# A change to a kernel

A Trainium2 kernel in raw Bass. Each change is traced through the code before it is run; then its result is given, and at the end why.

## The inputs

The reference program's inputs, by name, type and shape:

~~~text
x: float32 [625, 768]
src: int32 [20625]
dst: int32 [20625]
L0_gnn_W: float32 [768, 768]
L0_gnn_b: float32 [768]
L0_ffn_norm1_w: float32 [768]
L0_ffn_norm3_w: float32 [768]
L0_ffn_gate_w: float32 [8, 768]
L0_ffn_w1: float32 [8, 1024, 768]
L0_ffn_b1: float32 [8, 1024]
L0_ffn_w2: float32 [8, 768, 1024]
L0_ffn_b2: float32 [8, 768]
L0_ffn_w3: float32 [8, 1024, 768]
L0_ffn_b3: float32 [8, 1024]
L0_ffn_fc1_w: float32 [2048, 768]
L0_ffn_fc1_b: float32 [2048]
L0_ffn_fc2_w: float32 [768, 2048]
L0_ffn_fc2_b: float32 [768]
L1_gnn_W_fc: float32 [64, 64]
L1_gnn_attn_l: float32 [12, 64]
L1_gnn_attn_r: float32 [12, 64]
L1_gnn_W_res: float32 [64, 64]
L1_ffn_norm_w: float32 [768]
L1_ffn_router_w: float32 [8, 768]
L1_ffn_gate_w: float32 [8, 1536, 768]
L1_ffn_up_w: float32 [8, 1536, 768]
L1_ffn_down_w: float32 [8, 768, 1536]
~~~

## The kernel

This version passes the check below. Parts that the changes do not touch are left out, as marked.

~~~python
import concourse.bass as bass
from concourse import mybir
from contextlib import ExitStack
F32 = mybir.dt.float32
F16 = mybir.dt.float16
BF16 = mybir.dt.bfloat16
I32 = mybir.dt.int32
ALU = mybir.AluOpType
ACT = mybir.ActivationFunctionType
AX = mybir.AxisListType
T, D, H = 625, 768, 12
HD = D // H
# ... lines 13 to 15 left out
P, NT = 125, 5
KC = D // 128
# ... lines 18 to 24 left out
RING = 4
WS = 64.0
NEG = -1e30
BANK = 512
# ... lines 29 to 36 stand in the diff
        self.wide = D * (3 if gated else 2)
        self.cols = self.wide + (2 if bias else 0)
        self.raw = [sem(f"{name}_unit_loaded{r}") for r in range(RING)]
        self.hi = sem(f"{name}_unit_high")
# ... lines 41 to 54 left out
def bass_gnn_moe_stack(nc, x, src, dst, gnn_w, vecs, gate0, gate1, units0, units_s, units1,
                       bias_out, w_heads, attn_lr, out):
    ctx = ExitStack()
    with ctx:
        def sb(name, shape, dt=F32):
            return ctx.enter_context(nc.sbuf_tensor(name, shape, dt))
        def sem(name):
            return ctx.enter_context(nc.semaphore(name))
# ... lines 63 to 69 left out
        big = sb("big", [128, 7500])
        ext = sb("ext", [128, 6500])
# ... lines 72 to 74 left out
        wh = sb("wh", [128, RING, 3 * D], F16)
        wl = sb("wl", [128, RING, 3 * D], F16)
        ident = sb("ident", [128, 128])
# ... lines 78 to 100 left out
        cols = sb("cols", [P, 12, NT])
        a12 = sb("a12", [P, 2, NT, H + 1])
        region = lambda t, a, n: t[:, a:a + n]
        xf = xfb[:, :, 0:D]
        ft = xfb[:, :, :].rearrange("p t (h e) -> p t h e", h=H)
        tD = region(big, 0, KC * T).rearrange("p (c n) -> p c n", c=KC)
# ... lines 107 to 113 stand in the diff
        xTl = region(big, 3840, 768).bitcast(F16).rearrange("p (c n) -> p c n", c=KC)
        sbuf = region(big, 4608, 512).rearrange("p (s n) -> p s n", s=2)
        tbuf = region(big, 5120, 512).rearrange("p (s n) -> p s n", s=2)
        hh = region(big, 5632, 256).bitcast(F16).rearrange("p (s n) -> p s n", s=2)
        hl = region(big, 5888, 256).bitcast(F16).rearrange("p (s n) -> p s n", s=2)
# ... lines 119 to 124 stand in the diff
        relu2 = wh[0:P, :, :].rearrange("p a n -> p (a n)").bitcast(F32)[:, 0:NT * T]\
            .rearrange("p (s n) -> p s n", s=NT)
        wl32 = wl[:, :, :].rearrange("p a n -> p (a n)").bitcast(F32)
        junk = wl32[0:P, 0:T]
        wheads = wl32[:, 640:896]
        alr = ext[0:P, 0:2 * D].rearrange("p (a n) -> p a n", a=2)
        prod = ext[0:P, 1536:1536 + 2 * D].rearrange("p (a n) -> p a n", a=2)
        rows = ext[0:P, 0:6 * D].rearrange("p (s k n) -> p s k n", s=2, k=3)
        raw = [raw01[:, 0, :], raw01[:, 1, :], region(ext, 0, 3 * D + 2), region(ext, 2400, 3 * D + 2)]
        iota16 = sb("iota16", [P, T], F16)
        ps = ctx.enter_context(nc.psum_tensor("ps", [128, 8 * BANK], F32))
        def bank(b, n=1):
# ... lines 137 to 142 stand in the diff
        s_edge = sem("s_edge")
        s_wg = sem("s_wg")
        s_vec = [sem(f"s_vec{i}") for i in range(2)]
        s_small = sem("s_small")
        s_zero = sem("s_zero")
# ... lines 148 to 157 left out
        s_rowsok = sem("s_rowsok")
        s_tp = sem("s_tp")
        s_tpe = sem("s_tpe")
        s_hmm = sem("s_hmm")
# ... lines 162 to 176 stand in the diff
        s_lg = sem("s_lg")
        s_lge = sem("s_lge")
        s_lx = sem("s_lx")
# ... lines 180 to 206 left out
        s_tpa = sem("s_tpa")
# ... lines 208 to 226 left out
        def ffn_sync(sp, ph, n_pass, routed):
# ... lines 228 to 232 left out
            def load(i, e, u):
# ... lines 234 to 238 left out
                sp.dma_start(raw[u % RING][:, 0:ph.cols], unit).then_inc(ph.raw[u % RING], 16)
# ... lines 240 to 246 left out
        def ffn_pool(pool, ph, n_pass):
# ... lines 248 to 253 left out
            with pool.Fori(0, n_pass) as i:
# ... lines 255 to 261 left out
                pool.sem_inc(ph.yfree, 1)
        def ffn_scalar(act, ph, n_pass):
            half = ph.n // 2
            def high(i, u):
                g = i * ph.ic + u
                act.wait_ge(ph.raw[u % RING], i * (16 * ph.ic // RING) + 16 * (u // RING) + 16)
                act.wait_ge(ph.down, g + 1)
                if ph.bias:
                    nc.scalar.activation(bsm[:, u % RING, 0:1], raw[u % RING][:, ph.wide:ph.wide + 1], ACT.Copy)
                nc.scalar.activation(wh[:, u % RING, 0:ph.wide], raw[u % RING][:, 0:ph.wide], ACT.Copy,
                                     scale=WS).then_inc(ph.hi, 1)
            def x_high(i):
                for k in range(3):
                    act.wait_ge(ph.xt, i * 3 + k + 1)
                    src_ = bank(6 + k % 2).rearrange("p (c n) -> p c n", c=2)[:, :, 0:ph.n]
                    nc.scalar.activation(xTh[:, 2 * k:2 * k + 2, 0:ph.n], src_, ACT.Copy).then_inc(ph.xhi, 1)
# ... lines 278 to 280 left out
            with act.Fori(0, n_pass) as i:
                for u in range(ph.ic):
# ... lines 283 to 291 left out
                    nc.scalar.activation(sbuf[:, u % 2, 0:ph.n], a, ACT.Silu, bias=bias,
                                         scale=1.0 / WS).then_inc(ph.silu, 1)
# ... lines 294 to 296 left out
                nc.scalar.activation(yrows[0:half, 0, :], ps[0:half, 0:D], ACT.Copy,
                                     scale=1.0 / WS).then_inc(ph.ya, 1)
        def ffn_vector(dve, ph, n_pass):
            half = ph.n // 2
            def low(i, u):
                g = i * ph.ic + u
                dve.wait_ge(ph.hi, g + 1 + RING)
                if ph.bias and ph.gated:
                    nc.vector.tensor_scalar(bsm[:, u % RING, 1:2], raw[u % RING][:, ph.wide + 1:ph.wide + 2],
                                            WS, None, ALU.mult)
                nc.vector.scalar_tensor_tensor(
                    out=wl[:, u % RING, 0:ph.wide], in0=raw[u % RING][:, 0:ph.wide], scalar=WS,
                    in1=wh[:, u % RING, 0:ph.wide], op0=ALU.mult, op1=ALU.subtract).then_inc(ph.lo, 1)
            def x_low(i):
                for k in range(3):
                    dve.wait_ge(ph.xhi, i * 3 + k + 1)
                    src_ = bank(6 + k % 2).rearrange("p (c n) -> p c n", c=2)[:, :, 0:ph.n]
                    nc.vector.tensor_tensor(xTl[:, 2 * k:2 * k + 2, 0:ph.n], src_,
                                            xTh[:, 2 * k:2 * k + 2, 0:ph.n], ALU.subtract).then_inc(ph.xlo, 1)
# ... lines 316 to 318 left out
            with dve.Fori(0, n_pass) as i:
                for u in range(ph.ic):
# ... lines 321 to 323 left out
                    s_ = sbuf[:, u % 2, 0:ph.n]
                    h_, l_ = hh[:, u % 2, 0:ph.n], hl[:, u % 2, 0:ph.n]
                    if ph.gated:
                        gate = bank(4 + u % 2)[:, 256:256 + ph.n]
                        t_ = tbuf[:, u % 2, 0:ph.n]
                        if ph.bias:
                            dve.wait_ge(ph.lo, g + 1 + RING)
                            nc.vector.scalar_tensor_tensor(out=t_, in0=gate, scalar=bsm[:, u % RING, 1:2],
                                                           in1=s_, op0=ALU.add, op1=ALU.mult).then_inc(ph.hseq, 1)
                        else:
                            nc.vector.tensor_tensor(t_, gate, s_, ALU.mult).then_inc(ph.hseq, 1)
                        dve.wait_ge(ph.hseq, g * 2 + 1)
                        nc.vector.tensor_scalar(h_, t_, 1.0 / WS, None, ALU.mult).then_inc(ph.hseq, 1)
                        dve.wait_ge(ph.hseq, g * 2 + 2)
                        nc.vector.scalar_tensor_tensor(out=l_, in0=t_, scalar=1.0 / WS, in1=h_, op0=ALU.mult,
                                                       op1=ALU.subtract).then_inc(ph.h, 1)
                    else:
                        nc.vector.tensor_copy(h_, s_).then_inc(ph.hseq, 1)
                        dve.wait_ge(ph.hseq, g + 1)
                        nc.vector.tensor_tensor(l_, s_, h_, ALU.subtract).then_inc(ph.h, 1)
# ... lines 344 to 346 left out
                nc.vector.tensor_scalar(yrows[0:half, 1, :], ps[0:half, 2 * BANK:2 * BANK + D], 1.0 / WS, None,
                                        ALU.mult).then_inc(ph.yv, 1)
        def ffn_tensor(pe, ph, n_pass):
# ... lines 350 to 356 left out
            def rows_transposed(k, wait):
                if wait is not None:
# ... lines 359 to 407 left out
        def head_cols(rows_, j, q, width=HD):
            c = j * (2 * width) + width * q
            return rows_[:, c:c + width] if isinstance(c, int) else rows_[:, bass.ds(c, width)]
        def lagged(op, j, m, lag, first):
            if m >= lag:
                op(j, m - lag)
            elif not first:
                op(j - 1, m - lag + 10)
        @block.sync
        def _(sp):
# ... lines 418 to 426 left out
            sp.wait_ge(s_const, C_ZERO)
            sp.dma_start(x_slots.rearrange("(t p) d -> p t d", p=128),
                         raw01[:, 0:1, 0:D].to_broadcast([128, NTAB * B // 128, D])).then_inc(s_zero, 16)
            sp.dma_start(x_shared.rearrange("(t p) d -> p t d", p=GS // 2),
                         raw01[0:GS // 2, 0:1, 0:D].to_broadcast([GS // 2, 2 * NG + 2, D])).then_inc(s_zero, 16)
            sp.dma_start(y_slots[NE * B:NPMAX * B, :].rearrange("(t p) d -> p t d", p=128),
                         raw01[:, 0:1, 0:D].to_broadcast([128, (NPMAX - NE) * B // 128, D])).then_inc(s_zero, 16)
            sp.wait_ge(s_zero, 48)
# ... lines 435 to 438 left out
            sp.wait_ge(s_rowsok, R_XF0)
            sp.dma_start(x_shared[0:T, :].rearrange("(t p) d -> p t d", p=P), xf[:, :, :]).then_inc(s_lx, 16)
# ... lines 441 to 456 left out
        def _(pool):
            for ph in (ph_s, ph_0, ph_1):
                pool.sem_inc(ph.hi, RING)
                pool.sem_inc(ph.lo, RING)
                pool.sem_inc(ph.down, RING)
                pool.sem_inc(ph.h, 2)
                pool.sem_inc(ph.ya, 1)
                pool.sem_inc(ph.yv, 1)
# ... lines 465 to 472 stand in the diff
            nc.gpsimd.iota(iota16[:, :], pattern=[[1, T]], base=0, channel_multiplier=0,
                           allow_small_or_imprecise_dtypes=True).then_inc(s_const, 1)
            nc.gpsimd.memset(raw01[:, 0, 0:D], 0.0).then_inc(s_const, 1)
            nc.gpsimd.memset(ident[:, :], 0.0).then_inc(s_const, 1)
            nc.gpsimd.memset(ones[:, :], 1.0).then_inc(s_const, 1)
            pool.wait_ge(s_const, 4)
            nc.gpsimd.affine_select(out=ident[:, :], in_=ident[:, :], compare_op=ALU.not_equal, fill=1.0, base=0,
                                    pattern=[[-1, 128]], channel_multiplier=1).then_inc(s_const, 1)
            nc.gpsimd.affine_select(out=tri[:, :], in_=ones[0:P, 0:P], compare_op=ALU.is_gt, fill=0.0, base=0,
                                    pattern=[[1, P]], channel_multiplier=-1).then_inc(s_const, 1)
            for k, (base, step) in enumerate(((0, 1), (0, B), ((NE - 1) * B, -B))):
                nc.gpsimd.iota(cst8[:, k, :, :], pattern=[[0, NT], [step, NE]], base=base, channel_multiplier=0,
                               allow_small_or_imprecise_dtypes=True).then_inc(s_const, 1)
            nc.gpsimd.iota(tabf[:, 0, :, :], pattern=[[1, NTAB], [0, NE]], base=-NE, channel_multiplier=0,
                           allow_small_or_imprecise_dtypes=True).then_inc(s_const, 1)
            nc.gpsimd.iota(tab1[:, 0, :], pattern=[[1, NTAB + 1]], base=0, channel_multiplier=0,
                           allow_small_or_imprecise_dtypes=True).then_inc(s_const, 1)
            def scatter(layer):
                pool.wait_ge(s_slot, layer + 1)
                pool.wait_ge(s_zero, 48)
                for k in range(2):
                    for t in range(NT):
                        pool.indirect_dma_start(
                            out=x_slots, out_offset=bass.IndirectOffsetOnAxis(ap=slots_i[:, k, t:t + 1], axis=0),
                            in_=xf[:, t, :], in_offset=None).then_inc(s_scat, 16)
                pool.wait_ge(s_scat, (layer + 1) * 16 * 2 * NT)
            def gather(layer):
                for t in range(NT):
                    s = t % 2
                    if t >= 2 or layer:
                        pool.wait_ge(s_add, layer * NT + t - 1 if t >= 2 else NT)
                    for k in range(2):
                        pool.indirect_dma_start(
                            out=rows[:, s, k, :], out_offset=None, in_=y_slots,
                            in_offset=bass.IndirectOffsetOnAxis(ap=slots_i[:, k, t:t + 1], axis=0)
                        ).then_inc(s_gat[s], 16)
# ... lines 509 to 514 stand in the diff
            fence(pool, F_ROUTE0)
            ffn_pool(pool, ph_s, NG)
            fence(pool, F_SHARED)
            ffn_pool(pool, ph_0, passes(pool))
# ... lines 519 to 521 left out
            with pool.Fori(0, H * NT // 10) as j:
                for m in range(10):
                    n = j * 10 + m
                    pool.wait_ge(s_ge, n + 1 + NT)
                    nc.gpsimd.tensor_tensor(prob[:, m % 5, :], prob[:, m % 5, :], cds[:, m % 5, :],
                                            ALU.mult).then_inc(s_pc, 1)
# ... lines 528 to 534 left out
        def _(act):
# ... lines 536 to 546 left out
            def transposed_out():
                for c in range(1, KC, 2):
                    act.wait_ge(s_tp, KC * (count["tpa"] // 3) + c + 1)
                    nc.scalar.activation(tD[:, c, :].rearrange("p (t n) -> p t n", t=NT),
                                         tiles5(bank(6, 2), 128), ACT.Copy).then_inc(s_tpa, 1)
                    count["tpa"] += 1
# ... lines 553 to 562 left out
            for i in range(NT):
                act.wait_ge(s_cT, i + 1)
                nc.scalar.activation(cds[:, i, :].rearrange("p (k n) -> p k n", k=NT),
                                     tiles5(bank(4 + 2 * (i % 2), 2), P), ACT.Copy).then_inc(s_cda, 1)
            root()
            fence(act, F_GRAPH)
# ... lines 569 to 596 stand in the diff
                act.wait_ge(s_lge, count_route[0] + 1)
                nc.scalar.activation(sm[:, 1, :, :], sm[:, 0, :, :], ACT.Exp).then_inc(s_sel, 1)
                count_route[0] += 1
            count_route = [0]
# ... lines 601 to 616 left out
            def clamp(j, m):
# ... lines 618 to 623 left out
                ab = ps[0:P, q * 1024:q * 1024 + T]
                nc.scalar.activation(relu1[:, m % 5, :], ab, ACT.Relu, scale=-1.0,
                                     bias=cols[:, 2 + q, m % 5:m % 5 + 1])
                nc.scalar.activation(relu2[:, m % 5, :], ab, ACT.Relu, scale=-0.2,
                                     bias=cols[:, 4 + q, m % 5:m % 5 + 1]).then_inc(s_r, 1)
# ... lines 629 to 642 stand in the diff
                    lagged(odd_out, j, m, 4, first)
                    lagged(gexp, j, m, 2, first)
                    clamp(j, m)
            gat_turn(0, True)
            with act.Fori(1, H // 2) as j:
# ... lines 648 to 661 left out
        def _(dve):
# ... lines 663 to 675 left out
            def layernorm():
# ... lines 677 to 683 left out
                nc.vector.tensor_scalar(rs[:, 0, :], mv[:, :, 1], 1e-5, None, ALU.add).then_inc(s_var, 1)
# ... lines 685 to 689 left out
            def rmsnorm(eps, v, n_vec):
                nc.vector.tensor_scalar(rs[:, 2, :], rs[:, 3, :], 1.0, None, ALU.mult).then_inc(s_var, 1)
# ... lines 692 to 700 left out
                ins.then_inc(s_rowsok, 1)
            def transposed_out():
                for c in range(0, KC, 2):
                    dve.wait_ge(s_tp, KC * (count["tp"] // 3) + c + 1)
                    nc.vector.tensor_copy(tD[:, c, :].rearrange("p (t n) -> p t n", t=NT),
                                          tiles5(bank(4, 2), 128)).then_inc(s_tpe, 1)
                    count["tp"] += 1
            dve.wait_ge(s_edge, 32)
            nc.vector.tensor_copy(edges_f[:, :, :], edges_i[:, :, :])
            dve.wait_ge(s_x, 16)
            layernorm()
# ... lines 712 to 721 stand in the diff
                    dve.wait_ge(s_cmm, c - EU + 1)
                for a in range(2):
                    col = edges_f[:, a, bass.ds(c, 1)] if not isinstance(c, int) else edges_f[:, a, c:c + 1]
# ... lines 725 to 733 left out
            nc.vector.tensor_copy(CT[:, 4, 4 * P:T], bank(6)[0:P, 0:P]).then_inc(s_ctv, 1)
# ... lines 735 to 740 left out
            nc.vector.tensor_scalar(rs[:, 0, :], rs[:, 0, :], 1.0, None, ALU.add).then_inc(s_var, 1)
# ... lines 742 to 748 left out
            nc.vector.memset(dot[0:1, 0:1], 0.0).then_inc(s_rowsok, 1)
            for i in range(NT):
                dve.wait_ge(s_agg, i + 1)
                step(nc.vector.tensor_tensor(z[:, i, :], ps[0:P, (i % 2) * 1024:(i % 2) * 1024 + D], xf[:, i, :],
                                             ALU.add))
                nc.vector.scalar_tensor_tensor(out=xres[:, i, :], in0=z[:, i, :], scalar=dinv[:, i:i + 1],
                                               in1=xres[:, i, :], op0=ALU.mult, op1=ALU.add).then_inc(s_aggv, 1)
            dve.wait_ge(s_aggv, NT)
# ... lines 757 to 797 stand in the diff
                bc = lambda a: a.unsqueeze(2).to_broadcast([P, NT, NE])
                per_t = lambda a: a.unsqueeze(1).to_broadcast([P, NT, NE])
                tmp, p, oh, sel, cand = sm[:, 0], sm[:, 1], [sm[:, 2], sm[:, 3]], sm[:, 4], sm[:, 5]
                p2, slot = sm[:, 6], sm[:, 7]
                top, best = rs[:, 0, :], rs[:, 1, :]
                dve.wait_ge(s_lg, layer + 1)
                lg = bank(0)[0:P, 0:NT * NE].rearrange("p (t e) -> p t e", t=NT)
                step(nc.vector.tensor_reduce(top, lg, AX.X, ALU.max))
                nc.vector.tensor_tensor(tmp, lg, bc(top), ALU.subtract).then_inc(s_lge, 1)
                dve.wait_ge(s_sel, layer + 1)
# ... lines 808 to 821 left out
                nc.vector.tensor_tensor(sel, oh[0], oh[1], ALU.add).then_inc(s_rd, 1)
                if layer == 0:
# ... lines 824 to 827 left out
                    nc.vector.tensor_tensor(cmb[:, :, 0:NE], tmp, cand, ALU.add).then_inc(s_cm, 1)
                dve.wait_ge(s_rk, layer + 1)
# ... lines 830 to 834 left out
                at = 1
                for k, d in enumerate((1, 2, 4)):
                    step(nc.vector.tensor_copy(s8[:, 2 + k, :], s8[:, at, :]))
                    step(nc.vector.tensor_tensor(s8[:, 2 + k, d:NE], s8[:, at, d:NE], s8[:, at, 0:NE - d], ALU.add))
                    at = 2 + k
# ... lines 840 to 861 left out
            def combine(layer):
                if layer == 0:
                    dve.wait_ge(s_cmT, 1)
                    nc.vector.tensor_copy(cmbT[:, :].rearrange("e (t n) -> e t n", t=NT),
                                          tiles5(bank(0, 2), NE + 1)).then_inc(s_cmTv, 1)
                for t in range(NT):
# ... lines 868 to 880 left out
                    nc.vector.tensor_tensor(xres[:, t, :], xres[:, t, :], z[:, t, :], ALU.add).then_inc(s_add, 1)
            rmsnorm(1e-5, 0, 32)
            dve.wait_ge(s_rowsok, R_XF0)
# ... lines 884 to 896 left out
            nc.vector.memset(ft[:, :, :, HD:HD + 1], 1.0).then_inc(s_rowsok, 1)
            transposed_out()
            for n in range(NT * KC):
                dve.wait_ge(s_ft, n + 1)
                t, c = divmod(n, KC)
                nc.vector.tensor_copy(ft[:, t, 2 * c:2 * c + 2, 0:HD],
                                      bank(n % 4)[0:P, 0:128].rearrange("p (h e) -> p h e", h=2)).then_inc(s_ftv, 1)
# ... lines 904 to 916 left out
            def own_row(h, q):
                col = ident[0:H, bass.ds(h, 1)] if not isinstance(h, int) else ident[0:H, h:h + 1]
                nc.vector.tensor_scalar(a1m[:, q, :], a1T, col, None, ALU.mult).then_inc(s_am, 1)
            def edge_top(h, q, t):
                nc.vector.tensor_tensor_reduce(out=junk, in0=ps[0:P, q * 1024:q * 1024 + T], in1=mask[:, t, :],
                                               scale=1.0, scalar=-3e38, op0=ALU.add, op1=ALU.max,
                                               accum_out=cols[:, q, t:t + 1]).then_inc(s_gm, 1)
            def shifts(h, q):
# ... lines 925 to 927 left out
                nc.vector.tensor_tensor(cols[:, 8, :], cols[:, q, :], a2, ALU.add).then_inc(s_gseq, 1)
                dve.wait_ge(s_gseq, h * 3 + 1)
                nc.vector.scalar_tensor_tensor(out=cols[:, 9, :], in0=cols[:, 8, :], scalar=0.2, in1=cols[:, 8, :],
                                               op0=ALU.mult, op1=ALU.max).then_inc(s_gseq, 1)
                dve.wait_ge(s_gseq, h * 3 + 2)
                nc.vector.tensor_tensor(cols[:, 2 + q, :], cols[:, 9, :], a2, ALU.subtract).then_inc(s_gseq, 1)
                nc.vector.scalar_tensor_tensor(out=cols[:, 4 + q, :], in0=a2, scalar=-0.2, in1=cols[:, 9, :],
                                               op0=ALU.mult, op1=ALU.add).then_inc(s_gb, 1)
# ... lines 936 to 942 left out
            def merge(j, m):
                n = j * 10 + m
                dve.wait_ge(s_r, n + 1 + 2 * NT)
                nc.vector.tensor_tensor(relu1[:, m % 5, :], relu1[:, m % 5, :], relu2[:, m % 5, :],
                                        ALU.min).then_inc(s_rm, 1)
            def even_out(j, m):
# ... lines 949 to 961 stand in the diff
                dve.wait_ge(s_rd, N_RD + n * 2 + 1)
                nc.vector.reciprocal(cols[:, 10 + q, t:t + 1], cols[:, 10 + q, t:t + 1]).then_inc(s_rd, 1)
                dve.wait_ge(s_rd, N_RD + n * 2 + 2)
                at = head_cols(z[:, t, :], j, q)
                nc.vector.scalar_tensor_tensor(out=at, in0=bank(5 + 2 * (m % 2))[0:P, 256:256 + HD],
                                               scalar=cols[:, 10 + q, t:t + 1], in1=at, op0=ALU.mult,
                                               op1=ALU.add).then_inc(s_pvv, 1)
# ... lines 969 to 984 left out
            with dve.Fori(1, H // 2) as j:
                gat_turn(j, False)
            for m in range(10, 15):
                gat_fin(H // 2 - 1, m - 5)
                if m < 14:
# ... lines 990 to 996 stand in the diff
            step(ins)
            layernorm()
            rmsnorm(1e-6, 1, 32)
            dve.wait_ge(s_rowsok, R_XF1)
            route(1)
# ... lines 1002 to 1007 left out
        def _(pe):
            count = {"tp": 0}
            def transpose_rows(rows_):
                for c in range(KC):
                    k = count["tp"]
                    done = s_tpe if c % 2 == 0 else s_tpa
                    if k >= 2:
                        pe.wait_ge(done, (k - c) // 2 + c // 2)
                    o = bank(4 + 2 * (c % 2), 2)
                    for t in range(NT):
                        ins = nc.tensor.transpose(o[:, t * 128:t * 128 + P], rows_[:, t, c * 128:(c + 1) * 128],
                                                  ident[0:P, 0:P])
                    ins.then_inc(s_tp, 1)
                    count["tp"] += 1
            def transposed(k):
                pe.wait_ge(s_tpe, 3 * k)
                pe.wait_ge(s_tpa, 3 * k)
            pe.wait_ge(s_const, C_ALL)
            pe.wait_ge(s_rowsok, R_Z0)
# ... lines 1027 to 1038 left out
            def edge_chunk(j, s, first, last):
                pe.wait_ge(s_hot, j * EU + s + 1)
                for i in range(NT):
# ... lines 1042 to 1044 left out
                    at = 5 * BANK + i * P if i < 4 else 6 * BANK
# ... lines 1046 to 1066 left out
            pe.wait_ge(s_rowsok, R_HS)
# ... lines 1068 to 1077 left out
            def weighted_rows(j, m, width):
                for k in range(NT):
                    ins = nc.tensor.matmul(bank(5 + 2 * (m % 2))[0:P, 256:256 + width], probT[:, m % 5, k, :],
                                           head_cols(xfb[:, k, :], j, m // 5, width),
                                           start=k == 0, stop=k == NT - 1)
                ins.then_inc(s_pv, 1)
            def prob_transposed(m):
                o = bank(4 + 2 * (m % 2), 2)
                for k in range(NT):
# ... lines 1087 to 1124 stand in the diff
                transpose_rows(xf)
                transposed(n_transposed)
                pe.wait_ge(s_small, 48)
                for t in range(NT):
                    for c in range(KC):
# ... lines 1130 to 1136 stand in the diff
                        ins = nc.tensor.matmul(o, ones[0:P, 0:P], sm[:, 4, k, :], start=k == 0,
                                               stop=t == NT and k == NT - 1)
# ... lines 1139 to 1145 stand in the diff
            ffn_tensor(pe, ph_0, passes(pe))
            fence(pe, F_EXP0)
            pe.wait_ge(s_cm, 1)
            for t in range(NT):
                ins = nc.tensor.transpose(bank(0, 2)[0:NE + 1, t * 128:t * 128 + P], cmb[:, t, :], ident[0:P, 0:P])
            ins.then_inc(s_cmT, 1)
            pe.wait_ge(s_cmTv, 1)
            for t in range(NT):
                if t >= 2:
                    pe.wait_ge(s_add, t - 1)
                for n0, n1 in ((0, BANK), (BANK, D)):
                    ins = nc.tensor.matmul(ps[0:P, (1 + t % 2) * 1024 + n0:(1 + t % 2) * 1024 + n1],
                                           cmbT[:, t * P:(t + 1) * P], bout[:, n0:n1], start=True, stop=True)
                ins.then_inc(s_bo, 1)
# ... lines 1160 to 1166 stand in the diff
                if n >= 4:
                    pe.wait_ge(s_fta, n - 3)
                nc.tensor.matmul(bank(n % 4)[0:P, 0:256], tD[:, c, t * P:(t + 1) * P], wheads,
# ... lines 1170 to 1175 left out
            def source_term(h, q):
                pe.wait_ge(s_am, h + 2)
                pe.wait_ge(s_r, h * NT + NT)
                for n0, n1 in ((0, BANK), (BANK, T)):
                    ins = nc.tensor.matmul(ps[0:P, q * 1024 + n0:q * 1024 + n1], ones[0:H, 0:P],
                                           a1m[:, q, n0:n1], start=True, stop=True)
                ins.then_inc(s_ab, 1)
            pe.wait_ge(s_fta, NT * KC)
            source_term(0, 0)
            def gat_transposed(j, m):
# ... lines 1186 to 1192 stand in the diff
                weighted_rows(j, m, HD + 1)
            def gat_turn(j, first):
                for m in range(10):
# ... lines 1196 to 1198 left out
                    lagged(gat_rows, j, m, 4, first)
            gat_turn(0, True)
            with pe.Fori(1, H // 2) as j:
                gat_turn(j, False)
            for m in range(10, 14):
# ... lines 1204 to 1210 stand in the diff
            fence(pe, F_EXP1)
def kernel(x, src, dst, L0_gnn_W, L0_gnn_b, L0_ffn_norm1_w, L0_ffn_norm3_w, L0_ffn_gate_w, L0_ffn_w1, L0_ffn_b1,
           L0_ffn_w2, L0_ffn_b2, L0_ffn_w3, L0_ffn_b3, L0_ffn_fc1_w, L0_ffn_fc1_b, L0_ffn_fc2_w, L0_ffn_fc2_b,
# ... lines 1214 to 1253 left out
~~~

## The check

Each version is built for the chip and then run in the instruction-level simulator with its race detector on. The run must end, and the outputs must be finite and agree with the reference within bounds. A version can fail by a data race, a semaphore race, a deadlock, NaN or inf, wrong values, a read of memory that it has not written, or a refusal by the build. The simulator fills memory that was never written with NaN and refuses most reads of bytes that still belong to an earlier tile.

## Change 1, to the kernel above

~~~diff
--- before.py
+++ after.py
@@ -29,8 +29,8 @@
 C_ZERO, C_ALL = 2, 11
 F_GRAPH, F_MHA, F_ROUTE0, F_SHARED, F_EXP0, F_LAYER0, F_GAT, F_ROUTE1, F_EXP1 = range(1, 10)
 R_Z0, R_HS, R_XN0, R_XF0, R_Z1, R_XF1 = range(1, 7)
-N_MHA = H * NT
-N_RD = N_MHA + 1
+N_ATT = H * NT
+N_RD = 1
 class Phase:
     def __init__(self, sem, name, ic, gated, bias, n, rows):
         self.ic, self.gated, self.bias, self.n, self.rows = ic, gated, bias, n, rows
@@ -107,7 +107,6 @@
         CT = big[0:P, 3750:3750 + NT * T].rearrange("p (t n) -> p t n", t=NT)
         a1T = big[0:H, 3750:4375]
         a1m = big[0:H, 4375:5625].rearrange("p (s n) -> p s n", s=2)
-        cur = big[:, 3750:5000].rearrange("p (s n) -> p s n", s=2)
         xrows = region(big, 0, 2 * D).rearrange("p (t d) -> p t d", t=2)
         yrows = region(big, 1536, 2 * D).rearrange("p (t d) -> p t d", t=2)
         xTh = region(big, 3072, 768).bitcast(F16).rearrange("p (c n) -> p c n", c=KC)
@@ -119,6 +118,13 @@
         bsm = region(big, 6144, 8).rearrange("p (s n) -> p s n", s=RING)
         wg = region(ext, 0, KC * D).rearrange("p (c n) -> p c n", c=KC)
         hot = ext[0:P, 4608:4608 + 1875].bitcast(F16).rearrange("p (s a n) -> p s a n", s=EU, a=2)
+        vst = region(big[0:P, :], 0, 3840).bitcast(F16).rearrange("p (t h e) -> p t h e", t=NT, h=H)
+        sides = region(big, 3840, 1875).bitcast(F16).rearrange("p (s q n) -> p s q n", s=3, q=2)
+        outT = region(big, 5715, T)
+        outn = big[0:P, 6340:6340 + NT * HD].rearrange("p (t e) -> p t e", t=NT)
+        pT = ext[0:P, 0:6250].bitcast(F16).rearrange("p (s q k n) -> p s q k n", s=2, q=2, k=NT)
+        ident16 = sb("ident16", [128, 128], F16)
+        both = sb("both", [128, HD])
         prob = ext[0:P, 0:NT * T].rearrange("p (s n) -> p s n", s=NT)
         probT = ext[0:P, NT * T:2 * NT * T].rearrange("p (s k n) -> p s k n", s=NT, k=NT)
         relu1 = raw01[0:P, :, :].rearrange("p a n -> p (a n)")[:, 0:NT * T].rearrange("p (s n) -> p s n", s=NT)
@@ -137,6 +143,13 @@
             return ps[:, b * BANK:(b + n) * BANK]
         def tiles5(two_banks, parts):
             return two_banks[0:parts, 0:NT * 128].rearrange("p (t n) -> p t n", t=NT)[:, :, 0:P]
+        prob32 = relu1
+        def score_bank(m, n0=0, n1=T):
+            at = (0, 1, 0, 0, 1)[m % 5] * 1024
+            return ps[0:P, at + n0:at + n1]
+        def side_bank(s, t=None):
+            v = bank(2, 2).bitcast(F16)[:, s * NT * 128:(s + 1) * NT * 128].rearrange("p (t n) -> p t n", t=NT)
+            return v[:, :, 0:P] if t is None else v[:, t, 0:P]
         s_const = sem("s_const")
         s_fence = sem("s_fence")
         s_x = sem("s_x")
@@ -162,15 +175,24 @@
         s_hev = sem("s_hev")
         s_agg = sem("s_agg")
         s_aggv = sem("s_aggv")
-        s_cur = sem("s_cur")
-        s_curv = sem("s_curv")
-        s_hd = sem("s_hd")
+        s_vh = sem("s_vh")
+        s_vl = sem("s_vl")
+        s_sides = sem("s_sides")
+        s_sidea = sem("s_sidea")
+        s_sidev = sem("s_sidev")
+        s_mT = sem("s_mT")
+        s_mTh = sem("s_mTh")
+        s_mTl = sem("s_mTl")
+        s_mpv = sem("s_mpv")
+        s_mout = sem("s_mout")
+        s_mback = sem("s_mback")
+        s_mrec = sem("s_mrec")
+        s_mfin = sem("s_mfin")
+        s_madd = sem("s_madd")
         s_s = sem("s_s")
         s_mx = sem("s_mx")
-        s_mxn = sem("s_mxn")
         s_exp = sem("s_exp")
         s_pT = sem("s_pT")
-        s_pTe = sem("s_pTe")
         s_pv = sem("s_pv")
         s_pvv = sem("s_pvv")
         s_rd = sem("s_rd")
@@ -465,8 +487,11 @@
                 pool.sem_inc(ph.yfree, 1)
             for s_ in (s_ge, s_pT, s_pv, s_rm):
                 pool.sem_inc(s_, NT)
-            for s_ in (s_exp, s_pTe, s_pvv):
+            for s_ in (s_exp, s_pvv):
                 pool.sem_inc(s_, 2)
+            for s_ in (s_mTl, s_mfin, s_madd):
+                pool.sem_inc(s_, 1)
+            pool.sem_inc(s_mpv, 2 * NT)
             pool.sem_inc(s_evv, 1)
             pool.sem_inc(s_eva, 1)
             pool.sem_inc(s_r, 2 * NT)
@@ -509,6 +534,10 @@
                     if layer == 0:
                         pool.dma_start(rows[:, s, 2, :], y_shared[t * P:(t + 1) * P, :]).then_inc(s_gat[s], 16)
             fence(pool, F_GRAPH)
+            with pool.Fori(0, H) as h:
+                pool.wait_ge(s_mfin, h + 2)
+                at = z[:, :, bass.ds(h * HD, HD)]
+                nc.gpsimd.tensor_tensor(at, at, outn, ALU.add).then_inc(s_madd, 1)
             fence(pool, F_MHA)
             pool.wait_ge(s_lx, 16)
             scatter(0)
@@ -569,28 +598,47 @@
             root()
             squares()
             root()
-            transposed_out()
+            act.wait_ge(s_rowsok, R_XN0)
+            for t in range(NT):
+                nc.scalar.activation(vst[:, t, :, 0:HD], xf[:, t, :].rearrange("p (h e) -> p h e", h=H),
+                                     ACT.Copy).then_inc(s_vh, 1)
+            act.wait_ge(s_zero, 48)
+            def sides_out(h, q):
+                act.wait_ge(s_sides, h + 1)
+                for s, scale in ((0, 0.5), (1, 0.25)):
+                    ins = nc.scalar.activation(sides[:, s, q, :].rearrange("p (t n) -> p t n", t=NT),
+                                               side_bank(s), ACT.Copy, scale=scale)
+                ins.then_inc(s_sidea, 1)
             def exp(j, m):
-                n = j * 10 + m
-                act.wait_ge(s_mx, n + 1)
-                act.wait_ge(s_pT, n + 1)
-                nc.scalar.activation(prob[:, m % 5, :], ps[0:P, (m % 2) * 1024:(m % 2) * 1024 + T], ACT.Exp,
+                act.wait_ge(s_mx, j * 10 + m + 1)
+                nc.scalar.activation(prob32[:, m % 2, :], score_bank(m), ACT.Exp,
                                      bias=cols[:, m // 5, m % 5:m % 5 + 1],
                                      accum_out=cols[:, 2 + m // 5, m % 5:m % 5 + 1]).then_inc(s_exp, 1)
-            def prob_out(j, m):
-                n = j * 10 + m
-                act.wait_ge(s_pT, n + 1 + NT)
-                act.wait_ge(s_pv, n + 1)
-                nc.scalar.activation(probT[:, m % 5, :, :], tiles5(bank(4 + 2 * (m % 2), 2), P), ACT.Copy)\
-                    .then_inc(s_pTe, 1)
-            def mha_turn(j, first):
+            def high(j, m):
+                q, t = divmod(m, 5)
+                act.wait_ge(s_mT, j * 10 + m + 1)
+                act.wait_ge(s_mpv, j * 10 + 5 * q + 5)
+                nc.scalar.activation(pT[:, 0, q, :, t * P:(t + 1) * P], tiles5(bank(4, 2), P), ACT.Copy)\
+                    .then_inc(s_mTh, 1)
+            def sum_out(j, m):
+                act.wait_ge(s_mpv, j * 10 + 5 * (m // 5) + 10)
+                nc.scalar.activation(outT, bank(6, 2)[:, 0:T], ACT.Copy).then_inc(s_mout, 1)
+            def mha_turn(j, first, last):
                 for m in range(10):
-                    lagged(prob_out, j, m, 1, first)
+                    q, t = divmod(m, 5)
+                    if t == NT - 1 and not (first and q == 0):
+                        sum_out(j, m)
+                    lagged(high, j, m, 1, first)
                     exp(j, m)
-            mha_turn(0, True)
-            with act.Fori(1, H // 2) as j:
-                mha_turn(j, False)
-            prob_out(H // 2 - 1, 9)
+                    if t == 2 and not (last and q == 1):
+                        sides_out(j * 2 + q + 1, 1 - q)
+            sides_out(0, 0)
+            mha_turn(0, True, False)
+            with act.Fori(1, H // 2 - 1) as j:
+                mha_turn(j, False, False)
+            mha_turn(H // 2 - 1, False, True)
+            high(H // 2 - 1, 9)
+            sum_out(H // 2, 0)
             fence(act, F_MHA)
             def route():
                 transposed_out()
@@ -629,14 +677,14 @@
             def gexp(j, m):
                 n = j * 10 + m
                 act.wait_ge(s_rm, n + 1 + NT)
-                act.wait_ge(s_pT, N_MHA + n + 1)
+                act.wait_ge(s_pT, n + 1)
                 nc.scalar.activation(prob[:, m % 5, :], relu1[:, m % 5, :], ACT.Exp, scale=-1.0).then_inc(s_ge, 1)
             def odd_out(j, m):
                 if m % 2 == 0:
                     return
                 n = j * 10 + m
-                act.wait_ge(s_pT, N_MHA + n + 1 + NT)
-                act.wait_ge(s_pv, N_MHA + n + 1)
+                act.wait_ge(s_pT, n + 1 + NT)
+                act.wait_ge(s_pv, n + 1)
                 nc.scalar.activation(probT[:, m % 5, :, :], tiles5(bank(6, 2), P), ACT.Copy).then_inc(s_eva, 1)
             def gat_turn(j, first):
                 for m in range(10):
@@ -712,10 +760,13 @@
             nc.vector.memset(a12[:, :, :, :], 0.0).then_inc(s_rowsok, 1)
             transposed_out()
             dve.wait_ge(s_vec[0], 16)
+            dve.wait_ge(s_const, C_ALL)
+            nc.vector.tensor_copy(ident16[:, :], ident[:, :])
+            for a in range(2):
+                nc.vector.tensor_copy(both[64 * a:64 * a + 64, :], ident[64 * a:64 * a + 64, 64 * a:64 * a + 64])
             for t in range(NT):
                 ins = nc.vector.tensor_tensor(xres[:, t, :], xres[:, t, :], vec[:, 0, :], ALU.add)
             step(ins)
-            dve.wait_ge(s_const, C_ALL)
             def one_hot(j, s, first=False):
                 c = j * EU + s
                 if not first:
@@ -757,41 +808,53 @@
             fence(dve, F_GRAPH)
             layernorm()
             rmsnorm(1e-5, 1, 16)
-            transposed_out()
-            def chunk(j, scale, s):
-                from_ = tD[:, bass.ds(j, 1), :].rearrange("p a n -> p (a n)") if not isinstance(j, int) \
-                    else tD[:, j, :]
-                return nc.vector.tensor_scalar(cur[:, s, :], from_, scale, None, ALU.mult)
+            for t in range(NT):
+                dve.wait_ge(s_vh, t + 1)
+                nc.vector.tensor_tensor(vst[:, t, :, HD:2 * HD], xf[:, t, :].rearrange("p (h e) -> p h e", h=H),
+                                        vst[:, t, :, 0:HD], ALU.subtract).then_inc(s_vl, 1)
+            def side_out(h, q):
+                dve.wait_ge(s_sidea, h + 1)
+                nc.vector.tensor_scalar(sides[:, 2, q, :].rearrange("p (t n) -> p t n", t=NT), side_bank(2),
+                                        0.25, None, ALU.mult).then_inc(s_sidev, 1)
             def top(j, m):
-                n = j * 10 + m
-                dve.wait_ge(s_s, n + 1)
-                nc.vector.tensor_reduce(cols[:, m // 5, m % 5:m % 5 + 1],
-                                        ps[0:P, (m % 2) * 1024:(m % 2) * 1024 + T], AX.X, ALU.max,
+                dve.wait_ge(s_s, j * 10 + m + 1)
+                nc.vector.tensor_reduce(cols[:, m // 5, m % 5:m % 5 + 1], score_bank(m), AX.X, ALU.max,
                                         negate=True).then_inc(s_mx, 1)
-            def fin(j, m):
-                n = j * 10 + m
+            def low(j, m):
                 q, t = divmod(m, 5)
-                dve.wait_ge(s_pv, n + 1 + NT)
-                nc.vector.reciprocal(cols[:, 4 + q, t:t + 1], cols[:, 2 + q, t:t + 1]).then_inc(s_rd, 1)
-                dve.wait_ge(s_rd, n + 1)
-                at = head_cols(z[:, t, :], j, q)
-                nc.vector.scalar_tensor_tensor(out=at, in0=bank(5 + 2 * (m % 2))[0:P, 256:256 + HD],
-                                               scalar=cols[:, 4 + q, t:t + 1], in1=at, op0=ALU.mult,
-                                               op1=ALU.add).then_inc(s_pvv, 1)
-            def mha_turn(j, first):
-                chunk(j, 1.0, 0)
-                chunk(j, HD ** -0.5, 1).then_inc(s_cur, 1)
+                dve.wait_ge(s_mTh, j * 10 + m + 1)
+                nc.vector.tensor_tensor(pT[:, 1, q, :, t * P:(t + 1) * P], tiles5(bank(4, 2), P),
+                                        pT[:, 0, q, :, t * P:(t + 1) * P], ALU.subtract).then_inc(s_mTl, 1)
+            def sums_inverted(h, q):
+                dve.wait_ge(s_exp, h * 5 + 7)
+                nc.vector.reciprocal(cols[:, 4 + q, :], cols[:, 2 + q, :]).then_inc(s_mrec, 1)
+            def fin(h, q):
+                dve.wait_ge(s_mback, h + 1)
+                dve.wait_ge(s_mrec, h + 1)
+                dve.wait_ge(s_madd, h + 1)
+                nc.vector.tensor_tensor(outn, bank(6)[0:P, 0:NT * HD].rearrange("p (t e) -> p t e", t=NT),
+                                        cols[:, 4 + q, :].unsqueeze(2).to_broadcast([P, NT, HD]), ALU.mult)\
+                    .then_inc(s_mfin, 1)
+            def mha_turn(j, first, last):
                 for m in range(10):
+                    q, t = divmod(m, 5)
+                    if t == 0 and not first:
+                        fin(j * 2 + q - 2, q)
                     top(j, m)
-                    lagged(fin, j, m, 2, first)
-            dve.wait_ge(s_tpa, 2 * 3)
-            dve.wait_ge(s_tpe, 2 * 3)
-            mha_turn(0, True)
-            with dve.Fori(1, H // 2) as j:
-                mha_turn(j, False)
-            fin(H // 2 - 1, 8)
-            fin(H // 2 - 1, 9)
-            dve.wait_ge(s_pvv, N_MHA + 2)
+                    if t == 3 and not (last and q == 1):
+                        side_out(j * 2 + q + 1, 1 - q)
+                    lagged(low, j, m, 1, first)
+                    if t == 1 and not (first and q == 0):
+                        sums_inverted(j * 2 + q - 1, 1 - q)
+            side_out(0, 0)
+            mha_turn(0, True, False)
+            with dve.Fori(1, H // 2 - 1) as j:
+                mha_turn(j, False, False)
+            mha_turn(H // 2 - 1, False, True)
+            fin(H - 2, 0)
+            low(H // 2 - 1, 9)
+            sums_inverted(H - 1, 1)
+            fin(H - 1, 1)
             fence(dve, F_MHA)
             def route(layer):
                 transposed_out()
@@ -949,13 +1012,13 @@
                 if m % 2:
                     return
                 n = j * 10 + m
-                dve.wait_ge(s_pT, N_MHA + n + 1 + NT)
-                dve.wait_ge(s_pv, N_MHA + n + 1)
+                dve.wait_ge(s_pT, n + 1 + NT)
+                dve.wait_ge(s_pv, n + 1)
                 nc.vector.tensor_copy(probT[:, m % 5, :, :], tiles5(bank(4, 2), P)).then_inc(s_evv, 1)
             def gat_fin(j, m):
                 n = j * 10 + m
                 q, t = divmod(m, 5)
-                dve.wait_ge(s_pv, N_MHA + n + 1 + NT)
+                dve.wait_ge(s_pv, n + 1 + NT)
                 nc.vector.tensor_scalar(cols[:, 10 + q, t:t + 1],
                                         bank(5 + 2 * (m % 2))[0:P, 256 + HD:257 + HD], 1e-37, None, ALU.max)\
                     .then_inc(s_rd, 1)
@@ -990,7 +1053,7 @@
                     even_out(H // 2 - 1, m - 4)
                 if m < 11:
                     merge(H // 2 - 1, m - 1)
-            dve.wait_ge(s_pvv, 2 * N_MHA + 2)
+            dve.wait_ge(s_pvv, N_ATT + 2)
             for t in range(NT):
                 ins = nc.vector.scalar_tensor_tensor(out=xres[:, t, :], in0=z[:, t, :], scalar=0.0,
                                                      in1=xres[:, t, :], op0=ALU.max, op1=ALU.add)
@@ -1087,38 +1150,76 @@
                     ins = nc.tensor.transpose(o[0:P, k * 128:k * 128 + P], prob[:, m % 5, k * P:(k + 1) * P],
                                               ident[0:P, 0:P])
                 ins.then_inc(s_pT, 1)
-            pe.wait_ge(s_rowsok, R_XN0)
-            transpose_rows(xf)
-            def scores(j, m):
-                n = j * 10 + m
+            pe.wait_ge(s_vl, NT)
+            def sides_transposed(h):
+                for s, (e0, e1) in enumerate(((0, 2 * HD), (0, HD), (HD, 2 * HD))):
+                    for t in range(NT):
+                        rows_ = vst[:, t, bass.ds(h, 1), e0:e1] if not isinstance(h, int) \
+                            else vst[:, t, h:h + 1, e0:e1]
+                        rows_ = rows_.rearrange("p a e -> p (a e)") if s == 0 else rows_.to_broadcast([P, 2, HD])
+                        ins = nc.tensor.transpose(side_bank(s, t), rows_, ident16[0:P, 0:P])
+                ins.then_inc(s_sides, 1)
+            def scores(j, m, last):
                 q, t = divmod(m, 5)
-                pe.wait_ge(s_exp, n + 1)
+                if t == 0:
+                    pe.wait_ge(s_sidev, j * 2 + q + 1)
+                if t == 4 and not (last and q == 1):
+                    pe.wait_ge(s_sidev, j * 2 + q + 2)
+                else:
+                    pe.wait_ge(s_exp, j * 10 + m + (1, 1, 1, 2, 1)[t])
                 for n0, n1 in ((0, BANK), (BANK, T)):
-                    ins = nc.tensor.matmul(ps[0:P, (m % 2) * 1024 + n0:(m % 2) * 1024 + n1],
-                                           cur[64 * q:64 * q + 64, 1, t * P:(t + 1) * P],
-                                           cur[64 * q:64 * q + 64, 0, n0:n1], start=True, stop=True)
+                    for s in (1, 2):
+                        ins = nc.tensor.matmul(score_bank(m, n0, n1), sides[:, 0, q, t * P:(t + 1) * P],
+                                               sides[:, s, q, n0:n1], start=s == 1, stop=s == 2)
                 ins.then_inc(s_s, 1)
             def mha_transposed(j, m):
                 n = j * 10 + m
                 pe.wait_ge(s_exp, n + 3)
-                pe.wait_ge(s_pTe, n + 1)
-                pe.wait_ge(s_pvv, n + 1)
-                prob_transposed(m)
-            def mha_rows(j, m):
-                pe.wait_ge(s_pTe, j * 10 + m + 3)
-                weighted_rows(j, m, HD)
-            def mha_turn(j, first):
-                pe.wait_ge(s_cur, j + 1)
+                pe.wait_ge(s_mTl, n + 1)
+                for k in range(NT):
+                    ins = nc.tensor.transpose(bank(4, 2)[0:P, k * 128:k * 128 + P],
+                                              prob32[:, m % 2, k * P:(k + 1) * P], ident[0:P, 0:P])
+                ins.then_inc(s_mT, 1)
+            def weighted_chunk(h, q, k):
+                if k == 0:
+                    pe.wait_ge(s_mfin, h + 1)
+                    pe.wait_ge(s_mTl, h * 5 + 6)
+                v = vst[:, k, bass.ds(h, 1), :].rearrange("p a e -> p (a e)") if not isinstance(h, int) \
+                    else vst[:, k, h, :]
+                for s in range(2):
+                    for n0, n1 in ((0, BANK), (BANK, T)):
+                        ins = nc.tensor.matmul(bank(6, 2)[:, n0:n1], v, pT[:, s, q, k, n0:n1],
+                                               start=k == 0 and s == 0, stop=k == NT - 1 and s == 1)
+                ins.then_inc(s_mpv, 1)
+            def sum_back(h):
+                pe.wait_ge(s_mout, h + 1)
+                for t in range(NT):
+                    ins = nc.tensor.matmul(bank(6)[0:P, t * HD:(t + 1) * HD], outT[:, t * P:(t + 1) * P],
+                                           both[:, :], start=True, stop=True)
+                ins.then_inc(s_mback, 1)
+            def mha_turn(j, first, last):
                 for m in range(10):
-                    scores(j, m)
+                    q, t = divmod(m, 5)
+                    h = j * 2 + q
+                    scores(j, m, last)
+                    if t == 2 and not (last and q == 1):
+                        pe.wait_ge(s_exp, j * 10 + m + 2)
+                        sides_transposed(h + 1)
                     lagged(mha_transposed, j, m, 1, first)
-                    lagged(mha_rows, j, m, 2, first)
-            mha_turn(0, True)
-            with pe.Fori(1, H // 2) as j:
-                mha_turn(j, False)
+                    if not (first and q == 0):
+                        for k in ((), (0, 1), (2,), (3, 4), ())[t]:
+                            weighted_chunk(h - 1, 1 - q, k)
+                        if t == NT - 1:
+                            sum_back(h - 1)
+            sides_transposed(0)
+            mha_turn(0, True, False)
+            with pe.Fori(1, H // 2 - 1) as j:
+                mha_turn(j, False, False)
+            mha_turn(H // 2 - 1, False, True)
             mha_transposed(H // 2 - 1, 9)
-            mha_rows(H // 2 - 1, 8)
-            mha_rows(H // 2 - 1, 9)
+            for k in range(NT):
+                weighted_chunk(H - 1, 1, k)
+            sum_back(H - 1)
             fence(pe, F_MHA)
             def route(layer, n_transposed, ok):
                 pe.wait_ge(s_rowsok, ok)
@@ -1130,7 +1231,7 @@
                         ins = nc.tensor.matmul(bank(0)[0:P, t * NE:(t + 1) * NE], tD[:, c, t * P:(t + 1) * P],
                                                gates[:, layer, c, :], start=c == 0, stop=c == KC - 1)
                 ins.then_inc(s_lg, 1)
-                pe.wait_ge(s_rd, 60 + 1 if layer == 0 else N_RD + 2 * N_MHA + 1)
+                pe.wait_ge(s_rd, 1 if layer == 0 else N_RD + 2 * N_ATT + 1)
                 for t in range(NT + 1):
                     o = bank(0)[0:P, 64 + t * NE:64 + (t + 1) * NE] if t < NT else bank(0)[0:P, 128:128 + NE]
                     for k in range(min(t, NT)):
@@ -1139,7 +1240,7 @@
                     if t < NT:
                         ins = nc.tensor.matmul(o, tri[:, :], sm[:, 4, t, :], start=t == 0, stop=True)
                 ins.then_inc(s_rk, 1)
-            route(0, 3, R_XF0)
+            route(0, 2, R_XF0)
             fence(pe, F_ROUTE0)
             ffn_tensor(pe, ph_s, NG)
             fence(pe, F_SHARED)
@@ -1160,7 +1261,7 @@
             fence(pe, F_LAYER0)
             pe.wait_ge(s_rowsok, R_Z1)
             transpose_rows(z)
-            transposed(4)
+            transposed(3)
             pe.wait_ge(s_al, 16 * 6)
             for n in range(NT * KC):
                 t, c = divmod(n, KC)
@@ -1186,7 +1287,7 @@
                 n = j * 10 + m
                 pe.wait_ge(s_pc, n + 1)
                 pe.wait_ge(s_eva if m % 2 else s_evv, j * 5 + m // 2 + 1)
-                pe.wait_ge(s_pvv, N_MHA + n + 1)
+                pe.wait_ge(s_pvv, n + 1)
                 prob_transposed(m)
             def gat_rows(j, m):
                 pe.wait_ge(s_eva if m % 2 else s_evv, j * 5 + m // 2 + 2)
@@ -1204,7 +1305,7 @@
                 if m < 13:
                     gat_transposed(H // 2 - 1, m - 3)
                 gat_rows(H // 2 - 1, m - 4)
-            route(1, 5, R_XF1)
+            route(1, 4, R_XF1)
             fence(pe, F_GAT)
             fence(pe, F_ROUTE1)
             ffn_tensor(pe, ph_1, passes(pe))
~~~

### Trace

1. Hunks in order.
 - Constants: `N_MHA` becomes `N_ATT`; `N_RD` falls from 61 to 1.
 - Views: `cur` goes. `vst` (big 0..3840), `sides` (3840..5715), `outT` (5715..6340), `outn` (6340..6660), `pT` (ext 0..6250), `ident16` and `both` arrive.
 - `prob32 = relu1` (raw01). `score_bank` uses banks 0-1 or 2-3; `side_bank` is an fp16 view of banks 2-3.
 - Semaphores replaced, with initial values `s_mTl`, `s_mfin`, `s_madd` 1 and `s_mpv` 10.
 - Pool gains a loop adding `outn` to `z`.
 - Act, DVE and PE get a new attention phase.
 - GAT drops `N_MHA` offsets; `route` and `transposed` counts fall by one.

2. Sizes. `vst`: 3840 words = 7680 halves = 5·12·128. `sides`: 3750 halves = 3·2·625. `pT`: 12500 halves = 2·2·5·625. `outn` ends at 6660 of 7500. `side_bank` ends at half 1920 of 2048; tile s=1, t=3 starts at 640+384=1024, exactly the bank edge, so no tile crosses. Growth is 512 bytes per partition; the full total cannot be formed.

3. Arithmetic. Side 0 is 0.5·[xh;xl], side 1 is 0.25·[xh;xh], side 2 is 0.25·[xl;xl]. The two accumulated matmuls give 0.125·(xh+xl)·(xh+xl), and `HD ** -0.5` is 1/8. The weighted sum has `vst` stationary (125×128), giving [vh part; vl part] over 625 columns. `both` stacks two 64-identities, so `sum_back` adds the halves and transposes. The split of p into high and low in `pT` restores precision.

4. Are the fp16 transposes into PSUM legal? The Trainium skill (PSUM) says a 2-byte transpose writes two slots per word and an odd count zeroes the following half-word. Each tile has 125 elements from an even start with pitch 128, so the zero falls in unread slot 125. Input, identity and output are all fp16. The repeated operand `to_broadcast([P, 2, HD])` has only a free-dimension zero step; partitions stay in dim 0.

5. Score banks. Regions by t are 0,1,0,0,1. `s_exp` starts at 2. The wait n+1 means exps to n-2 are done: t=0 follows previous t=3 (n-2), t=1 follows previous t=4 (n-2), t=2 follows t=0 (n-2). t=3 waits n+2, covering t=2. t=4 waits `s_sidev` h+2, so `side_out(h+1)` has read region 1. The last head's t=4 waits n+1, covering t=1 at n-3. `sides_transposed(h+1)` at t=2 waits `j*10+m+2`, so exp(1) is done with banks 2-3. `top` precedes `exp` through `s_mx`. Act and DVE reads of bank 3 are split by `s_sidea`. No two engines meet in a bank here.

6. `prob32` slot m%2: can exp(m) overwrite what transpose m-2 reads? `exp` waits only `s_mx`. But `lagged(high, j, m, 1, first)` precedes it and waits `s_mT` ≥ m for trip m, so transpose m-1 is complete, and PE matmuls complete in order. Closed; m=0 of a later turn uses `high(j-1, 9)`.

7. `pT`. `high` waits `s_mpv` ≥ 5h+5 with 10 initial: heads to h-2 are consumed, the previous user of slot q. `weighted_chunk` waits `s_mTl` ≥ 5h+6: 1+5(h+1), all lows of head h. Transpose n waits `s_mTl` ≥ n+1, so low n-1 has left banks 4-5.

8. Banks 6-7. Chunk 0 of head h waits `s_mfin` ≥ h+1, so fins through h-1 have read bank 6. `sum_out` for head h-1 waits 10+5h, all its chunks. `sum_back` waits `s_mout`. The final `sum_out(H // 2, 0)` wants 70 = 10+60. `outT` reuse: the next `sum_out` follows chunks that PE issues after the previous `sum_back`. `start` is once per bank, since 0..512 and 512..625 lie in separate banks.

9. `fin`. It waits `s_mback` h+1, `s_mrec` h+1 and `s_madd` h+1 (adds to h-1). `sums_inverted` wants 5h+7 = 2+5(h+1). In turn 5, fins 8 and 9 run, and the tail gives 10 and 11; sums 9 and 10 run, and the tail gives 11. Pool waits `s_mfin` h+2; at h=11 that is 13 = 1+12.

10. Deadlock, a middle head h. t=2: PE scores, then sides after exp(1); act does exp(2) then `sides_out`. t=3: PE scores(3) after exp(2), transpose(2) after low(1), chunks 3 and 4; DVE top(3), `side_out`, low(2). t=4: PE scores(4) after `side_out`; act `sum_out` after chunk 4, which PE issued at t=3; then transpose(3) needs exp(3) and low(2), both earlier; `sum_back` follows `sum_out`. Next t=0: DVE `fin(h-1)` needs that `sum_back`. Each wait points backward. The last turn skips sides for head 12, and `side_out` stops likewise.

11. First writers. `ident16` and `both` follow `dve.wait_ge(s_const, C_ALL)`; PE sees them through `s_vl`, later on the same FIFO and after `step(ins)`. `vst` high is waited by `s_vh`, low by `s_vl`. Act starts only after `R_XN0`, which DVE signals after F_GRAPH, so CT, tD and hot are finished.

12. raw01 is newly live in this phase. Its zero-source DMAs are closed by `act.wait_ge(s_zero, 48)`. Unit loads into `raw[0]` stand in `ffn_sync`; the guard before the first load and lines 435 to 438 are left out, so nothing printed shows an early load.

13. The last Pool add, h=11, increments `s_madd` to 13, and no wait asks for 13. DVE then reads `z` in `rmsnorm(1e-5, 0, 32)` after `fence(dve, F_MHA)`. Pool reaches `fence(pool, F_MHA)` after its loop. If the fence counts issue only, this would race; if it drains, it is ordered. The Trainium skill (PSUM) states that an increment on a drain marks completion while one on a nop does not. The fence body is left out, so this remains a possibility, not a finding.

14. Offsets. `s_rd` at route 0: 1. GAT adds 120, then route 1 expects 1+120+1. `s_pvv` ends at 2+60 = `N_ATT + 2`. `s_pT`, `s_pv` keep their NT start and lose exactly 60. Transposes lose one set, so 2, 3, 4 fit.

15. Legality. The Pool add reads and writes SBUF only. `fin` has one PSUM input, as do `low` and `side_out`. PSUM writes come only from PE. The fp16 outputs of act and DVE land in SBUF, and accumulators are fp32 `cols`.

16. Weighing: no printed line yields a fault. The riskiest new access is the final `z` add on Pool, closed by `fence(pool, F_MHA)` if it drains; next is `prob32` in raw01, closed by `act.wait_ge(s_zero, 48)` and the `s_mT` wait. The forecast is a pass, with a data race as the chief alternative.

Verdict before the run: it passes the check (chance of passing: 73 in 100).

### Result

The version was refused by the build.

~~~text
AssertionError: matmul: the stationary operand (lhsT) lowers to [[15000, 125], [0, 2], [1, 64]], which must be a [K, M] pattern with exactly one free dimension (got 3 dims including the partition dim); slice or rearrange lhsT so its free dims merge (the compiler back end: "RHS AP can only have one free dimension")
  line 1352, in kernel: bass_gnn_moe_stack(nc, *args, result)
  line 1070, in bass_gnn_moe_stack: @block.tensor
  line 1214, in _: sides_transposed(0)
  line 1160, in sides_transposed: ins = nc.tensor.transpose(side_bank(s, t), rows_, ident16[0:P, 0:P])
~~~

## Trying a fix

The message says that a stationary operand lowers to [[15000, 125], [0, 2], [1, 64]]: beside the 125 partitions it has two free dimensions where one is allowed. In `sides_transposed(0)`, side 0 passes 128 adjacent halves of `vst` and is accepted. Side 1 takes `vst[:, t, h:h + 1, e0:e1]`, 64 wide, and `rows_.to_broadcast([P, 2, HD])` repeats it. The 0 step over 2 cannot merge with the step of 1 over 64. `transpose` takes its rows as the stationary operand. Step 4 called the repeat legal because dimension 0 kept the partitions. Side 2 has the same slip. The repair tried here puts one 64-wide part into both partition halves of `side_bank`. Doubled storage in `vst` would need 7680 words of `big`, which has 7500, so each half gets its own transpose.

~~~diff
--- before.py
+++ after.py
@@ -1153,10 +1153,10 @@
             pe.wait_ge(s_vl, NT)
             def sides_transposed(h):
-                for s, (e0, e1) in enumerate(((0, 2 * HD), (0, HD), (HD, 2 * HD))):
+                for s, parts in enumerate(((0, 1), (0, 0), (1, 1))):
                     for t in range(NT):
-                        rows_ = vst[:, t, bass.ds(h, 1), e0:e1] if not isinstance(h, int) \
-                            else vst[:, t, h:h + 1, e0:e1]
-                        rows_ = rows_.rearrange("p a e -> p (a e)") if s == 0 else rows_.to_broadcast([P, 2, HD])
-                        ins = nc.tensor.transpose(side_bank(s, t), rows_, ident16[0:P, 0:P])
+                        rows_ = vst[:, t, :, :].rearrange("p h e -> p (h e)")
+                        for a, part in enumerate(parts):
+                            ins = nc.tensor.transpose(side_bank(s, t)[64 * a:64 * a + 64, :],
+                                                      head_cols(rows_, h, part), ident16[0:P, 0:P])
                 ins.then_inc(s_sides, 1)
             def scores(j, m, last):
~~~

`head_cols(rows_, h, part)` starts at h * 128 + 64 * part and yields one contiguous free dimension for fixed and looped h. Outputs start at partitions 0 and 64, both legal column tiles, and `s_sides` still rises once, on the last transpose. The new risk is a 64-partition fp16 transpose whose output starts at partition 64. Because the build stopped early in this phase, a later refusal or race may still be hidden, so a pass is only moderately likely. Chance of passing: 66 in 100.

The patched version was refused by the build.

~~~text
AssertionError: matmul with a register-addressed operand needs every operand at partition 0; out starts at partition 64
  line 1070, in bass_gnn_moe_stack: @block.tensor
  line 1217, in _: mha_turn(j, False, False)
  line 1207, in mha_turn: sides_transposed(h + 1)
  line 1159, in sides_transposed: ins = nc.tensor.transpose(side_bank(s, t)[64 * a:64 * a + 64, :],
~~~

### A second try, on top of the first

The run shows that the first try's cause was right and its patch fell short. The old refusal is gone, and `sides_transposed(0)` and `mha_turn(0, True, False)` now build. The new message comes from `mha_turn(j, False, False)`. There j comes from `pe.Fori`, so `head_cols` takes its `bass.ds` branch and the stationary operand has a register address. That form needs every operand at partition 0, while the half with a = 1 writes `side_bank(s, t)` from partition 64, which the first try introduced. A repair has to supply fixed addresses for these transposes, or a doubled copy of each head at a fixed place, which would need new waits. The bounds are 1 and H // 2 - 1 = 5, both known at build time, so unrolling the PE's four middle turns makes h an integer and leaves order and counts unchanged.

~~~diff
--- before.py
+++ after.py
@@ -1214,5 +1214,5 @@
             sides_transposed(0)
             mha_turn(0, True, False)
-            with pe.Fori(1, H // 2 - 1) as j:
+            for j in range(1, H // 2 - 1):
                 mha_turn(j, False, False)
             mha_turn(H // 2 - 1, False, True)
~~~

With an integer j, every `vst` slice in the PE's attention phase is fixed, the form that turn 0 already built, and `lagged` accepts integers. Waits keep their values, and the other engines keep their loops because the streams meet only through semaphores. The new cost is a longer PE instruction stream. The remaining risk is a race or a numerical fault that both refusals hid, since this phase has not yet run. Chance of passing: 68 in 100.

The patched version passed the check.

The passing run confirms that 64-wide parts written from partitions 0 and 64 build with fixed addresses; the patched version was not run on a chip. The patch cures the fault. It gives up the PE's middle loop and uses 30 transposes a head for 15. "A repair has to supply fixed addresses" or a copy "at a fixed place" is too narrow: an adjacent repeat, 128 wide, could keep a register address with output at partition 0, if room for it were found outside `big`.

## Why change 1 failed

The deciding rule comes from the build: a stationary operand has one free dimension. The Trainium skill's TensorE page gives `out = in.T @ identity` beside `lhsT.T @ rhs`, which makes a transpose's data stationary.

The first patch met a second rule, also from the build: once one operand has a register address, every operand, the output included, starts at partition 0.

Before the change both rules were kept. The stationary slices of `cur` were single runs. They started at partition 64 for odd heads, but at fixed addresses, because VectorE's `chunk` resolved the looped index while copying into `cur`. The looped `weighted_rows` and `prob_transposed` wrote from partition 0.

On a chip. The build refuses this version, so no program exists and nothing reaches a chip.

The trace in hindsight. Step 4 looked at the exact operand and closed it wrongly: "The repeated operand `to_broadcast([P, 2, HD])` has only a free-dimension zero step; partitions stay in dim 0." It checked the partition rule and never asked which operand of the matmul the data becomes, or whether that operand may have two free dimensions. The code of change 1 flattens its view for `s == 0` with `rearrange`, which was a hint.

Step 15, headed legality, covered PSUM inputs, PSUM writers and dtypes but left out operand shapes for TensorE.

The first try checked the free dimension for fixed and looped h, but called partitions 0 and 64 legal column tiles without asking about the looped h. Checking the start partitions for the looped form separately was the missing question there.

Step 13 left a race on `z` open. The patched version keeps the same Pool loop and fence and passed with the race detector on, so no such race was reported. The counts in steps 7 and 8 hold on recounting.

To carry over. When a change feeds a new view to a TensorE transpose or as a matmul's lhsT, write out its lowered [step, count] pairs and check that the free dimensions merge into one. A zero-step repeat beside a unit-step run does not. If any operand takes its address from a loop register, check also that every operand, the output included, starts at partition 0.
